# A change to a kernel

A Trainium2 kernel in Tile. Each change is traced through the code before it is run; then its result is given, and at the end why.

## The inputs

The reference program's inputs, by name, type and shape:

~~~text
x: float32 [4, 512, 512]
ctx_512: float32 [4, 512, 128]
L0_xattn_W_k: float32 [128, 128]
L0_xattn_b_k: float32 [128]
L0_xattn_ln_gamma: float32 [512]
L0_xattn_ln_beta: float32 [512]
L0_ffn_router_w: float32 [16, 512]
L0_ffn_e_bias: float32 [16]
L0_ffn_gate_up_proj: float32 [16, 384, 512]
L0_ffn_down_proj: float32 [16, 512, 192]
L0_ffn_shared_gate_w: float32 [192, 512]
L0_ffn_shared_up_w: float32 [192, 512]
L0_ffn_shared_down_w: float32 [512, 192]
L1_xattn_Wq: float32 [512, 512]
L1_xattn_Wkv_expand: float32 [1024, 128]
L1_xattn_Wout: float32 [512, 512]
L1_ffn_W1: float32 [2048, 512]
L1_ffn_W2: float32 [512, 2048]
~~~

## The kernel

This version passes the check below. Parts that the changes do not touch are left out, as marked.

~~~python
from contextlib import ExitStack, nullcontext
import itertools
import numpy as np
import concourse.bacc as bacc
import concourse.bass as bass
import concourse.tile as tile
from concourse import bass_utils, mybir
F32 = mybir.dt.float32
F16 = mybir.dt.float16
BF16 = mybir.dt.bfloat16
I32 = mybir.dt.int32
I16 = mybir.dt.int16
U32 = mybir.dt.uint32
AF = mybir.ActivationFunctionType
ALU = mybir.AluOpType
AX = mybir.AxisListType
PSUM = bass.MemoryType.PSUM
DRAM = bass.MemoryType.DRAM
P = 128
B = 4
S = 512
D = 512
C = 128
NT = 16
E = 16
TOPK = 4
I = 192
NBLK = 79
NMAIN = 72
PREP = 3
FILL = (4, 4)
LAG = 3
HOTV = 2
STEPS = NT + 10
STAGES = (("inv", 11), ("hot", 10), ("down", 9), ("h", 8), ("route", 8), ("up", 7), ("soft", 6), ("sim", 5), ("front", 0))
BANKS = {"f": ("f", 2), "s": ("f", 2), "tr": ("tr", 1), "h": ("d", 1), "u": ("u", 2), "d": ("d", 1)}
LOV = 1
LOM = 1
PRIO = {}
WSTB = 2
WS = 64.0
IWS = 1.0 / 64.0
class K:
    def __init__(self, tc, nc, a):
        self.tc, self.nc, self.a = tc, nc, a
    def split(self, hi, lo, src, scale=1.0):
        nc = self.nc
        if scale == 1.0:
            nc.scalar.copy(hi, src)
            nc.vector.tensor_tensor(lo, src, hi, ALU.subtract)
        else:
            nc.scalar.activation(hi, src, AF.Copy, scale=scale)
            nc.vector.scalar_tensor_tensor(lo, src, scale, hi, ALU.mult, ALU.subtract)
    def consts(self, pool, tmp):
        nc, a = self.nc, self.a
        self.idf = pool.tile([P, P], F32, name="idf")
        nc.sync.dma_start(self.idf, a["ident"])
        self.idh = pool.tile([P, P], F16, name="idh")
        nc.vector.tensor_copy(self.idh, self.idf)
        self.trib = pool.tile([P, P], BF16, name="trib")
        self.oneb = pool.tile([P, P], BF16, name="oneb")
        self.nhalf = pool.tile([P, 4], F32, name="nhalf")
        nc.vector.memset(self.oneb, 1.0)
        nc.vector.memset(self.nhalf, -0.5)
        self.onef = pool.tile([P, 32], F32, name="onef")
        nc.vector.memset(self.onef, 1.0)
        c = tmp.tile([P, 401], F32, name="con")
        nc.sync.dma_start(c, a["con"])
        nc.vector.tensor_copy(self.trib, c[:, 0:P])
        self.tric = pool.tile([E, E], F32, name="tric")
        nc.vector.tensor_tensor(self.tric, c[0:E, 0:E], self.idf[0:E, 0:E], ALU.add)
        self.iotah = pool.tile([P, 2 * P], F16, name="iotah")
        nc.vector.tensor_copy(self.iotah, c[:, P:3 * P])
        self.iota = pool.tile([P, E], F32, name="iota")
        nc.vector.tensor_copy(self.iota, c[:, P:P + E])
        self.tok = pool.tile([P, NT], F32, name="tok")
        nc.vector.tensor_copy(self.tok, c[:, 3 * P:3 * P + NT])
        self.iop = pool.tile([P, 1], F32, name="iop")
        nc.vector.tensor_copy(self.iop, c[:, 400:401])
        self.pad = pool.tile([P, 1], F32, name="pad")
        nc.vector.tensor_scalar(self.pad, self.iop, float(B * S + 1), None, ALU.add)
    def rsqrt(self, out, var, eps):
        n = var.shape[-1]
        self.nc.gpsimd.tensor_scalar(out, var, eps, None, ALU.add)
        self.nc.gpsimd.tensor_tensor(out, out, self.nhalf[:, 0:n], ALU.pow)
    def transpose4(self, psp, src, tag="tr", bufs=1):
        ps = psp.tile([P, 512], F32, name=tag, bufs=bufs)
        for k in range(4):
            self.nc.tensor.transpose(ps[:, k * P:(k + 1) * P], src[:, k * P:(k + 1) * P], self.idf)
        return ps
    def phase_a(self, wk, work, psp, prep, mid, front, w0_load, w1_load):
        nc, a = self.nc, self.a
        ld = nc.sync.dma_start
        self.T = {}
        self.fr, self.mid = front, mid
        self.load_x(0, work)
        w = self.wa = {}
        def weight(n, sh, src, pool=wk):
            w[n] = pool.tile(sh, F32, name=n)
            ld(w[n], src)
        weight("wk", [P, P], a["wkT"])
        weight("bk", [P, 1], a["bk"])
        self.load_x(1, work)
        self.load_x(2, work)
        weight("gam", [P, S], a["gamma"].broadcast_to([P, S]), mid)
        weight("bet", [P, S], a["beta"].broadcast_to([P, S]), mid)
        weight("eb", [P, E], a["ebias"].broadcast_to([P, E]))
        w["sgu"] = wk.tile([P, 4, 400], F32, name="sgu")
        w["sdw"] = wk.tile([P, 2, D], F32, name="sdw")
        zh = wk.tile([P, P], F16, name="zh")
        nc.gpsimd.memset(zh, 0.0)
        self.invp = psp.tile([P, 512], F32, name="inv", bufs=1)
        nc.tensor.matmul(self.invp[:, 0:2 * P], lhsT=zh, rhs=self.iotah, start=True, stop=False)
        self.cum = work.tile([P, 1, E], BF16, name="cum", bufs=3)
        nc.vector.memset(self.cum, 0.0)
        for j in range(STEPS):
            if j == 2:
                ld(w["sgu"], a["sgu"])
                ld(w["sdw"], a["sdn"])
            if j == 8:
                for d in self.acc:
                    ld(d[B * S:, :], a["zero"])
            for f, o in STAGES:
                if 0 <= j - o < NT:
                    self.prio(f, getattr(self, "a_" + f), j - o, work, psp)
            if j + 3 < NT:
                self.load_x(j + 3, work)
            for f in prep[PREP * j:PREP * (j + 1)]:
                self.prio("prep", f)
            if j == NT:
                w0_load()
            if j == NT + 6:
                w1_load()
        assert not any(k[0] in ("pq", "am") for k in self.T)
        for f in prep[PREP * STEPS:]:
            f()
    def prio(self, n, f, *args):
        d = PRIO.get(n, 0)
        self.tc.cur_priority -= d
        f(*args)
        self.tc.cur_priority += d
    def load_x(self, i, work):
        x = self.T["x", i] = self.fr.tile([P, D], F32, name="x", bufs=3)
        self.nc.sync.dma_start(x, self.a["x"][i // 4, i % 4 * P:(i % 4 + 1) * P, :])
        if i % 4 == 0:
            c = self.T["c", i // 4] = self.fr.tile([P, S], F32, name="cx", bufs=1)
            self.nc.sync.dma_start(c, self.a["ctxT"][i // 4])
    def bank(self, n):
        n, b = BANKS[n]
        return dict(name=n, bufs=b)
    def a_front(self, i, work, psp):
        nc, T, w = self.nc, self.T, self.wa
        mm = nc.tensor.matmul
        b, t = divmod(i, 4)
        x = T.pop(("x", i))
        mv = work.tile([P, 1, 2], F32, name="mva", bufs=4)
        self.stats(work, mv[:, 0, :], x, "a")
        rs, nb = self.norm_coef(work, mv, 1e-5, "a")
        if t == 0:
            ps = psp.tile([P, 512], F32, **self.bank("f"))
            mm(ps, lhsT=w["wk"], rhs=T.pop(("c", b)), start=True, stop=True)
            kT = T["kT", b] = self.mid.tile([P, S], F32, name="kT", bufs=2)
            nc.scalar.activation(kT, ps, AF.Identity, bias=w["bk"], scale=1.0)
            kv = T["kv", b] = self.fr.tile([P, 4, P], F32, name="kv", bufs=1)
            ps = self.transpose4(psp, kT, *self.bank("f").values())
            nc.scalar.copy(kv.rearrange("p k c -> p (k c)"), ps)
            T["pt", b] = self.fr.tile([P, 4, S], F32, name="pt", bufs=1)
        xn = self.fr.tile([P, D], F32, name="xn", bufs=2)
        nc.scalar.activation(xn, x, AF.Identity, bias=nb, scale=rs)
        ps = self.transpose4(psp, xn, *self.bank("f").values())
        pt = T["pt", b]
        nc.scalar.copy(pt[:, :, t * P:(t + 1) * P], ps.rearrange("p (k c) -> p k c", k=4))
        if t == 3:
            kv = T.pop(("kv", b))
            ps = psp.tile([P, 512], F32, **self.bank("f"))
            for k in range(4):
                mm(ps, lhsT=kv[:, k, :], rhs=pt[:, k, :], start=k == 0, stop=k == 3)
            oT = T["oT", b] = self.mid.tile([P, S], F32, name="oT", bufs=2)
            nc.scalar.copy(oT, ps)
    def a_sim(self, i, work, psp):
        nc, T = self.nc, self.T
        b, t = divmod(i, 4)
        sc = 512.0 ** -0.5
        xr = T["xr", i] = work.tile([P, D], F32, name="xr", bufs=3)
        nc.sync.dma_start(xr, self.a["x"][b, t * P:(t + 1) * P, :])
        ps = psp.tile([P, 512], F32, **self.bank("s"))
        nc.tensor.matmul(ps, lhsT=T["oT", b][:, t * P:(t + 1) * P], rhs=T["kT", b], start=True, stop=True)
        mv = work.tile([P, 1, 2], F32, name="mvb", bufs=4)
        self.stats(work, mv[:, 0, :], ps, "b")
        rs, nb = self.norm_coef(work, mv, 1e-6 / (sc * sc), "b")
        t1 = T["t1", i] = self.mid.tile([P, S], F32, name="t1", bufs=3)
        nc.scalar.activation(t1, ps, AF.Identity, bias=nb, scale=rs)
        nc.gpsimd.tensor_tensor(t1, t1, self.wa["gam"], ALU.mult)
    def a_soft(self, i, work, psp):
        nc, T = self.nc, self.T
        xr = T.pop(("xr", i))
        t1 = T.pop(("t1", i))
        mx = work.tile([P, 2], F32, name="mx", bufs=4)
        nc.vector.tensor_tensor_reduce(t1, t1, self.wa["bet"], -1.0, 3.0e38, ALU.add, ALU.min, accum_out=mx[:, 0:1])
        nc.scalar.activation(t1, t1, AF.Exp, bias=mx[:, 0:1], scale=-1.0, accum_out=mx[:, 1:2])
        ri = work.tile([P, 1], F32, name="ri", bufs=4)
        nc.vector.reciprocal(ri, mx[:, 1:2])
        nc.vector.scalar_tensor_tensor(xr, t1, ri, xr, ALU.mult, ALU.add)
        nc.sync.dma_start(self.acc[0][i * P:(i + 1) * P, :], xr)
        mv = work.tile([P, 1, 2], F32, name="mvc", bufs=4)
        self.stats(work, mv[:, 0, :], xr, "c")
        rs, nb = self.norm_coef(work, mv, 1e-5, "c")
        x1n = T["x1n", i] = work.tile([P, D], F32, name="x1n", bufs=3)
        nc.scalar.activation(x1n, xr, AF.Identity, bias=nb, scale=rs)
        nc.sync.dma_start(self.xnd[i * P:(i + 1) * P, 0:D], x1n)
    def a_up(self, i, work, psp):
        nc, T = self.nc, self.T
        ps = self.transpose4(psp, T.pop(("x1n", i)), *self.bank("tr").values())
        xt = work.tile([P, D], F32, name="xt", bufs=2)
        nc.scalar.copy(xt, ps)
        ps = psp.tile([P, 512], F32, **self.bank("u"))
        for k in range(4):
            nc.tensor.matmul(ps[:, 0:400], lhsT=xt[:, k * P:(k + 1) * P], rhs=self.wa["sgu"][:, k, :], start=k == 0, stop=k == 3)
        if i % 2 == 0:
            T["lg", i // 2] = work.tile([P, 2, E], F32, name="lg", bufs=2)
        nc.vector.tensor_scalar(T["lg", i // 2][:, i % 2, :], ps[:, 384:400], -1.0, 87.0, ALU.mult, ALU.min)
        th = work.tile([P, I], F32, name="th", bufs=1)
        nc.scalar.activation(th, ps[:, 0:I], AF.Tanh, scale=0.5)
        nc.vector.scalar_tensor_tensor(th, th, 1.0, ps[:, 0:I], ALU.add, ALU.mult)
        h = T["h", i] = work.tile([P, I], F32, name="h", bufs=2)
        nc.vector.scalar_tensor_tensor(h, ps[:, I:2 * I], 0.5, th, ALU.mult, ALU.mult)
    def a_h(self, i, work, psp):
        nc, T = self.nc, self.T
        h = T.pop(("h", i))
        ps = psp.tile([P, 2, P], F32, **self.bank("h"))
        nc.tensor.transpose(ps[:, 0, :], h[:, 0:P], self.idf)
        nc.tensor.transpose(ps[0:64, 1, :], h[:, P:I], self.idf)
        hs = T["hs", i] = work.tile([P, 2, P], F32, name="hs", bufs=2)
        nc.scalar.copy(hs[:, 0, :], ps[:, 0, :])
        nc.scalar.copy(hs[0:64, 1, :], ps[0:64, 1, :])
    def a_down(self, i, work, psp):
        nc, T = self.nc, self.T
        hs = T.pop(("hs", i))
        sdw = self.wa["sdw"]
        ps = psp.tile([P, 512], F32, **self.bank("d"))
        nc.tensor.matmul(ps, lhsT=hs[:, 0, :], rhs=sdw[:, 0, :], start=True, stop=False)
        nc.tensor.matmul(ps, lhsT=hs[0:64, 1, :], rhs=sdw[0:64, 1, :], start=False, stop=True)
        ys = work.tile([P, D], F32, name="ys", bufs=2)
        nc.scalar.copy(ys, ps)
        nc.sync.dma_start(self.acc[1][i * P:(i + 1) * P, :], ys)
    def a_route(self, i, work, psp):
        if i % 2:
            pj, qj = self.route(i - 1, self.T.pop(("lg", i // 2)), self.wa["eb"], work, psp)
            for t in range(2):
                self.T["pq", i - 1 + t] = [z[:, t * TOPK:(t + 1) * TOPK] for z in (pj, qj)]
            if i == NT - 1:
                for t in range(NT):
                    self.a_hot(t, work, psp)
                    self.a_inv(t, work, psp)
    def a_hot(self, i, work, psp):
        if ("pq", i) in self.T:
            pj, qj = self.T.pop(("pq", i))
            self.T["am", i] = self.hot(i, pj, work), qj
    def a_inv(self, i, work, psp):
        if ("am", i) in self.T:
            am, qj = self.T.pop(("am", i))
            self.invert(i, am, qj, work)
    def stats(self, work, mv, src, tag):
        st = work.tile([P, 6], F32, name="st" + tag, bufs=8)
        self.nc.vector.bn_stats(st, src)
        self.nc.vector.bn_aggr(mv, st)
    def norm_coef(self, work, mv, eps, tag):
        n = mv.shape[1]
        rs = work.tile([P, n], F32, name="rs" + tag, bufs=4)
        nb = work.tile([P, n], F32, name="nb" + tag, bufs=4)
        self.rsqrt(rs, mv[:, :, 1], eps)
        self.nc.vector.scalar_tensor_tensor(nb, mv[:, :, 0], -1.0, rs, ALU.mult, ALU.mult)
        return rs, nb
    def h_split(self, work, psp, h, hh, hl, tag, bufs):
        nc = self.nc
        ps = psp.tile([P, 512], F32, name=tag, bufs=bufs)
        nc.tensor.transpose(ps[:, 0:P], h[:, 0:P], self.idf)
        nc.tensor.transpose(ps[:, P:2 * P], h[:, P:2 * P], self.idf)
        self.split(hh.rearrange("p a c -> p (a c)"), hl.rearrange("p a c -> p (a c)"), ps[:, 0:2 * P])
    def gate(self, h, u, sil, scale):
        nc = self.nc
        nc.vector.scalar_tensor_tensor(h[:, 0:P], u[:, 0:P], scale, sil[:, 0:P], ALU.mult, ALU.mult)
        dup = lambda z: z[:, P:I].rearrange("p (o f) -> p o f", o=1).broadcast_to([P, 2, 64])
        nc.vector.scalar_tensor_tensor(h[:, P:2 * P].rearrange("p (o f) -> p o f", o=2), dup(u), scale, dup(sil), ALU.mult, ALU.mult)
    def down(self, ps, hh, hl, w0, w1, w2):
        mm = self.nc.tensor.matmul
        mm(ps, lhsT=hh[:, 0, :], rhs=w0, start=True, stop=False)
        mm(ps, lhsT=hl[:, 0, :], rhs=w0, start=False, stop=False)
        mm(ps, lhsT=hh[:, 0, :], rhs=w1, start=False, stop=False)
        mm(ps, lhsT=hh[:, 1, :], rhs=w2, start=False, stop=False)
        return mm(ps, lhsT=hl[0:64, 1, :], rhs=w2[0:64], start=False, stop=True)
    def prep_gu(self, st, e, i):
        h = self.guh[:, e].rearrange("p k c -> p (k c)")
        l = self.gul[:, e].rearrange("p k c -> p (k c)")
        s = slice(i * 512, (i + 1) * 512)
        f = st.tile([P, 512], F32, name="wst", bufs=WSTB)
        self.nc.sync.dma_start(f, self.a["gu"][e, :, s])
        self.split(h[:, s], l[:, s], f, WS)
    def prep_down(self, st, e):
        nc = self.nc
        w = st.tile([P, 3, D], F16, name="dst", bufs=2)
        f = st.tile([P, 2, D], F32, name="dwf", bufs=1)
        nc.sync.dma_start(f, self.a["dn"][e])
        if e % LOV:
            nc.scalar.activation(w[:, 0, :], f[:, 0, :], AF.Copy, scale=WS)
            nc.vector.scalar_tensor_tensor(w[:, 1, :], f[:, 0, :], WS, w[:, 0, :], ALU.mult, ALU.subtract)
        else:
            (nc.scalar.mul if LOM else nc.gpsimd.tensor_scalar_mul)(f[:, 0, :], f[:, 0, :], WS)
            nc.scalar.copy(w[:, 0, :], f[:, 0, :])
            nc.gpsimd.tensor_tensor(w[:, 1, :], f[:, 0, :], w[:, 0, :], ALU.subtract)
        nc.scalar.activation(w[:, 2, :], f[:, 1, :], AF.Copy, scale=WS)
        nc.vector.scalar_tensor_tensor(w[64:, 2, :], f[64:, 1, :], WS, w[64:, 2, :], ALU.mult, ALU.subtract)
        nc.sync.dma_start(self.dnd[:, :, e, :], w)
    def blocks(self, wk, work, psp):
        nc, a = self.nc, self.a
        iob = self.iop
        cumb = self.cum[:, 0, :]
        ps = psp.tile([P, 512], F32, name="sm", bufs=1)
        nc.tensor.matmul(ps[:, 0:E], lhsT=self.oneb, rhs=cumb, start=True, stop=True)
        nc.tensor.matmul(ps[0:E, E:E + 1], lhsT=cumb, rhs=self.oneb[:, 0:1], start=True, stop=True)
        bi = work.tile([P, E + 1], I32, name="bi")
        nc.vector.tensor_scalar(bi[:, 0:E], ps[:, 0:E], 63.5, 1.0 / 128.0, ALU.add, ALU.mult)
        nc.vector.tensor_scalar(bi[0:E, E:E + 1], ps[0:E, E:E + 1], 63.5, 1.0 / 128.0, ALU.add, ALU.mult)
        nbk = work.tile([P, E], F32, name="nbk")
        nc.vector.tensor_copy(nbk, bi[:, 0:E])
        n1 = work.tile([E, 1], F32, name="n1")
        nc.vector.tensor_copy(n1, bi[0:E, E:E + 1])
        tr = work.tile([E, E], BF16, name="tr16")
        nc.vector.tensor_scalar(tr, self.tric[0:E, 0:E], n1, None, ALU.mult)
        ps = psp.tile([P, 512], F32, name="sm", bufs=1)
        nc.tensor.matmul(ps[:, 0:E], lhsT=self.oneb[0:E, :], rhs=tr, start=True, stop=True)
        bend = work.tile([P, E], F32, name="bend")
        nc.vector.tensor_copy(bend, ps[:, 0:E])
        boff = work.tile([P, E], F32, name="boff")
        nc.vector.tensor_tensor(boff, bend, nbk, ALU.subtract)
        cmp = work.tile([P, E], F32, name="cmp")
        nc.vector.tensor_scalar(cmp, bend, iob, None, ALU.is_le)
        ebk = work.tile([P, 1], F32, name="ebk")
        nc.vector.tensor_reduce(ebk, cmp, AX.X, ALU.add)
        nc.vector.tensor_scalar(ebk, ebk, float(E - 1), None, ALU.min)
        ohb = work.tile([P, E], F32, name="ohb")
        nc.vector.tensor_scalar(ohb, self.iota, ebk, None, ALU.is_equal)
        q = work.tile([P, E], F32, name="q")
        v = work.tile([P, 2], F32, name="v")
# ... lines 345 to 347 left out
        dg = work.tile([P, 2, 80], BF16, name="dg", bufs=1)
        nc.vector.tensor_scalar(dg[:, 0, :], self.idf[:, 0:80], v[:, 1:2], None, ALU.mult)
        nc.vector.tensor_scalar(dg[:, 1, :], self.idf[:, 0:80], ebk, None, ALU.mult)
        inv = work.tile([P, 2 * P], F32, name="invs", bufs=1)
        nc.scalar.copy(inv, self.invp[:, 0:2 * P])
        ps = psp.tile([P, 512], F32, name="sm", bufs=1)
        nc.tensor.matmul(ps[:, 0:160], lhsT=self.oneb, rhs=dg.rearrange("p a c -> p (a c)"), start=True, stop=True)
        et = wk.tile([1, 80], I32, name="et")
        nc.vector.tensor_copy(et, ps[0:1, 80:160])
        self.ebc = wk.tile([P, 80], F32, name="ebc")
        nc.scalar.copy(self.ebc, ps[:, 80:160])
        sel = work.tile([P, 2, 80], F32, name="sel", bufs=1)
        for h in range(2):
            nc.vector.tensor_scalar(sel[:, h, :], ps[:, 0:80], -128.0 * h, self.iop, ALU.add, ALU.is_equal)
        ps = psp.tile([P, 512], F32, name="sm", bufs=1)
        for h in range(2):
            nc.tensor.matmul(ps[:, 0:80], lhsT=inv[:, h * P:(h + 1) * P], rhs=sel[:, h, :], start=h == 0, stop=h == 1)
        idx = wk.tile([P, 80], I32, name="idx")
        nc.vector.tensor_scalar(idx, ps[:, 0:80], -1.0, 0.0, ALU.add, ALU.max)
        t = work.tile([P, 80], F32, name="pd", bufs=1)
        nc.vector.tensor_scalar(t, ps[:, 0:80], 0.0, self.pad, ALU.is_equal, ALU.mult)
        dst = wk.tile([P, 80], I32, name="dst")
        nc.vector.scalar_tensor_tensor(dst, ps[:, 0:80], -1.0, t, ALU.add, ALU.add)
        self.et, self.idx, self.dst = et, idx, dst
        self.nblk = wk.tile([1, 1], I32, name="nblk")
        nc.vector.tensor_copy(self.nblk, bend[0:1, E - 1:E])
    def moe(self, gp, work, psp, lo, hi, fill=()):
        nc = self.nc
        st = {}
        def fetch(i):
            gx = gp.tile([P, D + E], F32, name="gx", bufs=4)
            nc.gpsimd.indirect_dma_start(
                out=gx, out_offset=None, in_=self.xnd,
                in_offset=bass.IndirectOffsetOnAxis(ap=self.idx[:, i:i + 1], axis=0),
                bounds_check=B * S - 1, oob_is_err=False)
            st["gx", i] = gx
        def turn(i):
            gx = st.pop(("gx", i))
            ps = self.transpose4(psp, gx, "tr", 2)
            du = work.tile([P, E], F32, name="du", bufs=2)
            wt = work.tile([P, 1], F32, name="wt", bufs=6)
            nc.vector.scalar_tensor_tensor(du, self.iota, self.ebc[:, i:i + 1], gx[:, D:D + E], ALU.is_equal, ALU.mult, accum_out=wt)
            st["wt", i] = wt
            xh = work.tile([P, D], F16, name="xh", bufs=3)
            xl = work.tile([P, D], F16, name="xl", bufs=3)
            self.split(xh, xl, ps)
            st["x", i] = xh, xl
        def up(i):
            xh, xl = st.pop(("x", i))
            with (self.tc.issue_after(st["mark", i - 2].ins) if i >= lo + 2 else nullcontext()):
                ev = nc.tensor.value_load(self.et[0:1, i:i + 1], min_val=0, max_val=E - 1)
            ps = psp.tile([P, 512], F32, name="gu", bufs=2)
# ... lines 400 to 406 left out
            sil = work.tile([P, I], F32, name="sil")
            nc.scalar.activation(sil, ps[:, 0:I], AF.Silu, scale=IWS)
            h = work.tile([P, 2 * P], F32, name="h")
            self.gate(h, ps[:, I:2 * I], sil, IWS)
            st["h", i] = h, ev
        def hturn(i):
            h, ev = st.pop(("h", i))
            hh = work.tile([P, 2, P], F16, name="hh")
            hl = work.tile([P, 2, P], F16, name="hl")
            self.h_split(work, psp, h, hh, hl, "ht", 1)
            st["hh", i] = hh, hl, ev
        def down(i):
            hh, hl, ev = st.pop(("hh", i))
            ps = psp.tile([P, 512], F32, name="y", bufs=2)
            w = [z[:, bass.ds(ev, 1), :].rearrange("p a c -> p (a c)") for z in self.dw]
            self.down(ps, hh, hl, w[0], w[1], w[2])
            y = work.tile([P, D], F32, name="ysb", bufs=3)
            wt = st.pop(("wt", i))
            if i % 2:
                nc.scalar.activation(y, ps, AF.Copy, scale=wt)
            else:
                nc.vector.tensor_scalar(y, ps, wt, None, ALU.mult)
            nc.gpsimd.indirect_dma_start(
                out=self.acc[i % 2], out_offset=bass.IndirectOffsetOnAxis(ap=self.dst[:, i:i + 1], axis=0),
                in_=y, in_offset=None, bounds_check=B * S + P - 1, oob_is_err=True, compute_op=ALU.add)
        for i in range(lo - 5, hi + 1):
            for f, o in ((fetch, 5), (turn, 2), (up, 1), (hturn, 0), (down, -1)):
                if lo <= i + o < hi:
                    f(i + o)
            if i % 4 == 0 and 0 <= i // 4 < len(fill):
                fill[i // 4]()
    def route(self, i, lg, eb, work, psp):
        nc = self.nc
        N = 2
        sg = work.tile([P, N, E], F32, name="sg", bufs=2)
        nc.scalar.activation(sg, lg, AF.Exp)
        nc.vector.tensor_scalar(sg, sg, 1.0, None, ALU.add)
        nc.vector.reciprocal(sg, sg)
        sb = work.tile([P, N, E], F32, name="sb", bufs=2)
        nc.vector.tensor_tensor(sb, sg, eb.rearrange("p (o e) -> p o e", o=1).broadcast_to([P, N, E]), ALU.add)
        ix = work.tile([P, N, 8], U32, name="ix", bufs=2)
        for t in range(N):
            m8 = work.tile([P, 8], F32, name="m8", bufs=4)
            nc.vector.max(m8, sb[:, t, :])
            nc.vector.max_index(ix[:, t, :], m8, sb[:, t, :])
        ef = work.tile([P, N, 4], F32, name="ef", bufs=2)
        nc.vector.tensor_copy(ef, ix[:, :, 0:4])
        oh = work.tile([P, 4 * N, E], BF16, name="oh", bufs=2)
        oh4 = oh.rearrange("p (t j) e -> p t j e", j=4)
        nc.vector.tensor_tensor(
            oh,
            ef.rearrange("p t (j o) -> p (t j) o", o=1).broadcast_to([P, 4 * N, E]),
            self.iota.rearrange("p (o e) -> p o e", o=1).broadcast_to([P, 4 * N, E]), ALU.is_equal)
        mk = work.tile([P, N, E], BF16, name="mk", bufs=2)
        with nc.allow_low_precision("0/1 counts are exact in bfloat16"):
            nc.vector.tensor_reduce(mk, oh.rearrange("p (t j) e -> p t e j", j=4), AX.X, ALU.add)
        ps = psp.tile([P, 512], F32, name="sm", bufs=1)
        ps = ps[:, 0:N * E].rearrange("p (t e) -> p t e", t=N)
        nc.tensor.matmul(ps, lhsT=self.trib, rhs=mk, start=True, stop=False)
        nc.tensor.matmul(ps, lhsT=self.oneb, rhs=self.cum.broadcast_to([P, N, E]), start=False, stop=False)
        nc.tensor.matmul(ps[:, 1, :], lhsT=self.oneb, rhs=mk[:, 0, :], start=False, stop=True)
        cum = work.tile([P, 1, E], BF16, name="cum", bufs=3)
        cu = work.tile([P, 1, E], BF16, name="cu", bufs=2)
# ... lines 470 to 472 left out
        tmp = work.tile([P, N, 4, E], F32, name="tmp", bufs=2)
        nc.vector.tensor_tensor(tmp, oh4, ps.rearrange("p t (o e) -> p t o e", o=1).broadcast_to([P, N, 4, E]), ALU.mult)
        rv = work.tile([P, 4 * N], F32, name="rv", bufs=2)
        nc.vector.tensor_reduce(rv, tmp, AX.X, ALU.add)
        ri = work.tile([P, 4 * N], I32, name="rki", bufs=2)
        nc.vector.tensor_scalar(ri, rv, -63.5, 1.0 / 128.0, ALU.add, ALU.mult)
        rh = work.tile([P, 4 * N], F32, name="rkh", bufs=2)
        nc.vector.tensor_copy(rh, ri)
        pj = work.tile([P, 4 * N], F32, name="pj", bufs=3)
        nc.vector.scalar_tensor_tensor(pj, rh, -128.0, rv, ALU.mult, ALU.add)
        qj = work.tile([P, 4 * N], F32, name="qj", bufs=3)
        nc.vector.scalar_tensor_tensor(qj, ef.rearrange("p t j -> p (t j)"), 16.0, rh, ALU.mult, ALU.add)
        gm = work.tile([P, N, E], F32, name="gm", bufs=2)
        nc.vector.tensor_tensor(gm, sg, mk, ALU.mult)
        cs = work.tile([P, N], F32, name="cs", bufs=2)
        nc.vector.tensor_reduce(cs, gm, AX.X, ALU.add)
        nc.vector.tensor_scalar(cs, cs, 1e-20, WS, ALU.add, ALU.mult)
        nc.vector.reciprocal(cs, cs)
        nc.vector.tensor_tensor(gm, gm, cs.rearrange("p (t o) -> p t o", o=1).broadcast_to([P, N, E]), ALU.mult)
        nc.sync.dma_start(self.xnd[i * P:(i + N) * P, D:D + E].rearrange("(t p) e -> p t e", p=P), gm)
        return pj, qj
    def hot(self, i, pj, work):
        am = []
        eng = self.nc.vector if i >= NT - HOTV else self.nc.gpsimd
        for j in range(TOPK):
            t = work.tile([P, P], F16, name="am", bufs=12)
            eng.tensor_scalar(t, self.iotah[:, 0:P], pj[:, j:j + 1], None, ALU.is_equal)
            am.append(t)
        return am
    def invert(self, i, am, qj, work):
        nc = self.nc
        for j in range(TOPK):
            bm = work.tile([P, 2 * P], F16, name="bm", bufs=4)
            nc.vector.tensor_scalar(bm, self.iotah, qj[:, j:j + 1], self.tok[:, i:i + 1], ALU.is_equal, ALU.mult)
            for h in range(2):
                nc.tensor.matmul(self.invp[:, h * P:(h + 1) * P], lhsT=bm[:, h * P:(h + 1) * P], rhs=am[j],
                                 start=False, stop=i == NT - 1 and j == TOPK - 1 and h == 1)
    def combine(self, b, work):
        nc = self.nc
        x = self.xs[b] = work.tile([P, 4, D], F32, name="x2", bufs=2)
        n = 4 if b else 1
        for t in range(0, 4, n):
            r = slice((b * 4 + t) * P, (b * 4 + t + n) * P)
            s0, s1 = [d[r, :].rearrange("(t p) d -> p t d", p=P) for d in self.acc]
            nc.sync.dma_start(x[:, t:t + n, :], s0)
            nc.gpsimd.dma_start(x[:, t:t + n, :], s1, accum_op=ALU.add)
    def ln_t(self, work, psp, x, hi, lo, tag, pst, bufs, n=4):
        nc = self.nc
        for i in range(0, 4, n):
            mv = work.tile([P, n, 2], F32, name="mv" + tag)
# ... lines 523 to 525 left out
            for t in range(n):
                xn = work.tile([P, D], F32, name="xn" + tag, bufs=1)
# ... lines 528 to 532 left out
    def ctx_in(self, b, work):
        cf = work.tile([P, S], F32, name="xnf", bufs=1)
        self.nc.sync.dma_start(cf, self.a["ctxT"][b])
        ch = work.tile([P, S], F16, name="ch", bufs=1)
        cl = work.tile([P, S], F16, name="cl", bufs=1)
        self.split(ch, cl, cf)
        return ch, cl
    def attn_kv(self, b, w, work, psp):
# ... lines 541 to 543 left out
        for g in range(4):
            gs = slice(g * P, (g + 1) * P)
            vs = slice(512 + g * P, 512 + (g + 1) * P)
            ps = psp.tile([P, 512], F32, name="ff", bufs=2)
# ... lines 548 to 550 left out
            kk = work.tile([P, 2, S], F16, name="kk", bufs=1)
# ... lines 552 to 554 left out
            ps = psp.tile([P, 4, P], F32, name="ff", bufs=2)
# ... lines 556 to 560 left out
            v = work.tile([P, 4, P], F32, name="vv", bufs=1)
# ... lines 562 to 564 left out
    def attn_in(self, b, work, psp):
        xh = work.tile([P, 4, S], F16, name="xh", bufs=1)
        xl = work.tile([P, 4, S], F16, name="xl", bufs=1)
        self.xq[b] = xh, xl
        return self.ln_t(work, psp, self.xs[b], xh, xl, "q", "tp", 2, 4 if b else 2)
    def attn_q(self, u, w, work, psp):
        nc = self.nc
# ... lines 572 to 575 left out
        kst = work.tile([97, 4, S], F16, name="kst", bufs=3)
        qst = work.tile([97, 4, S], F16, name="qst", bufs=3)
        v = work.tile([P, 4, P], F32, name="v", bufs=2)
# ... lines 579 to 582 left out
        ps = psp.tile([P, 512], F32, name="tp", bufs=2)
# ... lines 584 to 589 left out
        qq = work.tile([P, 2, S], F16, name="qq", bufs=2)
# ... lines 591 to 595 left out
    def max_half(self, u, h2, work, psp):
# ... lines 597 to 599 left out
        if h2 == 0:
            self.nm[u] = work.tile([P, 4, 4], F32, name="nm", bufs=3)
        nm = self.nm[u]
        def score(o, hh, qt):
            mm(o, lhsT=qst[0:96, hh, qt * P:(qt + 1) * P], rhs=kst[0:96, hh, 0:(qt + 1) * P], start=True, stop=True)
        def row(o, hh, qt):
            wd = (qt + 1) * P
            ms = work.tile([P, 512], BF16, name="ms", bufs=2)
            nc.vector.tensor_tensor_reduce(ms[:, 0:wd], o, self.cmask[:, 512 - wd:512], -1.0 / 64.0, 3.0e38, ALU.add, ALU.min, accum_out=nm[:, hh, qt:qt + 1])
        A, C = h2, h2 + 1
        for js in (((A, 3, 0),), ((A, 2, 128), (A, 0, 0)), ((C, 3, 0),), ((C, 2, 128), (C, 0, 0)), ((A, 1, 0), (C, 1, 256))):
            ps = psp.tile([P, 512], F32, name="s", bufs=3)
# ... lines 612 to 616 left out
    def max_row(self, u, work, psp):
        nc = self.nc
        qst = self.stk[u][1]
        m = work.tile([P, 16], F16, name="m", bufs=2)
        nc.vector.tensor_copy(m, self.nm.pop(u).rearrange("p a b -> p (a b)"))
        ps = psp.tile([P, P], F16, name="tp", bufs=2)
        nc.tensor.transpose(ps[0:16, :], m, self.idh)
        mt = work.tile([16, P], F16, name="mt", bufs=2)
        nc.scalar.copy(mt, ps[0:16, :])
        nc.sync.dma_start(qst[96:97, :, :].rearrange("o h (t c) -> o (h t) c", c=P), mt)
    def av_half(self, u, h2, work, psp):
# ... lines 628 to 634 left out
        pt = work.tile([P, 2560], F32, name="pt", bufs=2)
        def score(o, c0, hh, kt):
            wd = 512 - kt * P
            mm(o[:, c0 % 512:c0 % 512 + wd], lhsT=kst[:, hh, kt * P:(kt + 1) * P], rhs=qst[:, hh, kt * P:512], start=True, stop=True)
            self.loc[u][hh, kt] = pt[:, c0:c0 + wd]
        A, C = h2, h2 + 1
        sel = {1: (0, 2, 512), 2: (1024, 2, 128), 3: (1536, 2, 128), 4: (2048, 2, 256)}
        for i, js in enumerate((((0, A, 0),), ((0, C, 0),), ((128, A, 1), (0, A, 3)), ((128, C, 1), (0, C, 3)), ((0, A, 2), (256, C, 2)))):
            ps = psp.tile([P, 512], F32, name="s", bufs=3)
            for c0, hh, kt in js:
                score(ps, i * 512 + c0, hh, kt)
            nc.scalar.activation(pt[:, i * 512:(i + 1) * 512], ps, AF.Exp, scale=sc)
            if i in sel:
                c0, n, st = sel[i]
                ap = pt[:, c0:c0 + n * st].rearrange("p (n c) -> p n c", n=n)[:, :, 0:P]
                self.sel = nc.gpsimd.affine_select(out=ap, in_=ap, pattern=[[0, n], [1, P]], compare_op=ALU.is_ge, fill=0.0, base=0, channel_multiplier=-1).ins
            yield
    def av_end(self, u, work, psp):
# ... lines 653 to 657 left out
        if g == 0:
            self.ao[b] = [work.tile([P, 4, S], F16, name=n, bufs=1) for n in ("aoh", "aol")]
        ri = work.tile([P, 512], F32, name="ri", bufs=1)
        ps = psp.tile([P, 512], F32, name="tp", bufs=2)
        av = psp.tile([P, 512], F32, name="av", bufs=1)
        for o, w in ((ps, None), (av, v)):
            for kt in range(4):
                for hh in range(4):
                    hs = slice(hh * 32, (hh + 1) * 32)
                    mm(o[hs, kt * P:512], lhsT=self.onef if w is None else w[:, kt, hs], rhs=loc[hh, kt], start=kt == 0, stop=kt == 3)
        nc.vector.reciprocal(ri, ps)
        nc.vector.tensor_tensor(ri, av, ri, ALU.mult)
        self.split(self.ao[b][0][:, g, :], self.ao[b][1][:, g, :], ri)
        yield
    def attn_out(self, b, w, work, psp):
# ... lines 673 to 676 left out
        for t in range(4):
            ts = slice(t * P, (t + 1) * P)
            ps = psp.tile([P, 512], F32, name="tp", bufs=2)
# ... lines 680 to 686 left out
    def ffn(self, b, x, w, work, psp):
# ... lines 688 to 690 left out
        xh = work.tile([P, 4, S], F16, name="fxh", bufs=1)
        xl = work.tile([P, 4, S], F16, name="fxl", bufs=1)
        st = {}
        def hid(hf, c):
            hs = slice(hf * 256, hf * 256 + 256)
            qi = st["qi", hf, c] = work.tile([P, 4, 512], I16, name="qi", bufs=2)
            for fp in range(4):
                ps = psp.tile([P, 512], F32, name="ff", bufs=2)
                for i in range(2):
                    f = c * 8 + fp * 2 + i
                    o = ps[:, i * 256:(i + 1) * 256]
                    for k in range(4):
                        lw = w["w1"][:, k, f * P:(f + 1) * P]
                        mm(o, lhsT=lw, rhs=xh[:, k, hs], start=k == 0, stop=False)
                        mm(o, lhsT=lw, rhs=xl[:, k, hs], start=False, stop=k == 3 and not full)
                        if full:
                            mm(o, lhsT=w["w1l"][:, k, f * P:(f + 1) * P], rhs=xh[:, k, hs], start=False, stop=k == 3)
                nc.vector.tensor_scalar(qi[:, fp, :], ps, 10.0, None, ALU.mult)
                yield
        def act(hf, c):
            if c == 0:
                st[hf] = [work.tile([P, 16, 256], F16, name=n, bufs=1) for n in ("ath", "atl")]
            ga = work.tile([P, 4, 512], F32, name="ga", bufs=1)
            nc.scalar.activation(ga, st["qi", hf, c], AF.Gelu_apprx_tanh, scale=0.1)
            for fp in range(4):
                s = slice(c * 8 + fp * 2, c * 8 + fp * 2 + 2)
                hi, lo = [z[:, s, :].rearrange("p a c -> p (a c)") for z in st[hf]]
                nc.vector.tensor_copy(hi, ga[:, fp, :])
                nc.gpsimd.tensor_tensor(lo, ga[:, fp, :], hi, ALU.subtract)
        def outp(hf, t):
            ts = slice(t * P, (t + 1) * P)
            r = b * S + (hf * 2 + t) * P
            y = work.tile([P, D], F32, name="yo", bufs=1)
            nc.sync.dma_start(y, self.x3d[r:r + P, :])
            ps = psp.tile([P, 512], F32, name="ff", bufs=2)
            ath, atl = st[hf]
            for f in range(16):
                mm(ps, lhsT=ath[:, f, ts], rhs=w["w2"][:, f, :], start=f == 0, stop=False)
                mm(ps, lhsT=atl[:, f, ts], rhs=w["w2"][:, f, :], start=False, stop=f == 15 and not full)
                if full:
                    mm(ps, lhsT=ath[:, f, ts], rhs=w["w2l"][:, f, :], start=False, stop=f == 15)
# ... lines 732 to 749 left out
    def check_w(self, work, src, hi):
        nc = self.nc
        f = work.tile([P, 512], F32, name="wf", bufs=1)
        nc.sync.dma_start(f, src)
        du = work.tile([P, 512], BF16, name="ms", bufs=2)
        nc.vector.scalar_tensor_tensor(du, f, 1.0, hi, ALU.mult, ALU.not_equal, accum_out=self.neq[:, self.nneq:self.nneq + 1])
        self.nneq += 1
    def load_attn(self, wp, work):
        nc, a = self.nc, self.a
        w = self.w = {}
        for n, sh in (("kvh", [P, 1024]), ("kvl", [P, 1024]), ("qh", [P, 4, 512]), ("ql", [P, 4, 512]), ("oh", [P, 4, 512]), ("ol", [P, 4, 512])):
            w[n] = wp.tile(sh, F16, name="w_" + n)
        fl = lambda z: z.rearrange("p k n -> p (k n)")
        def step(src, hi, lo, s, scale):
            f = work.tile([P, 512], F32, name="wst", bufs=4)
            nc.sync.dma_start(f, src[:, s])
            self.split(hi[:, s], lo[:, s], f, scale)
# ... lines 767 to 771 left out
    def layer1(self, wp, work, psp):
        nc, a = self.nc, self.a
        w = self.w
        for n, sh in (("w1", [P, 4, 2048]), ("w2", [P, 16, 512])):
            w[n] = wp.tile(sh, F16, name="w_" + n)
        fl = lambda z: z.rearrange("p k n -> p (k n)")
        self.cmask = wp.tile([P, 512], F32, name="cmask")
        nc.sync.dma_start(self.cmask, a["cmask"])
        self.neq = wp.tile([P, 32], F32, name="neq")
        self.nneq = 0
        self.xs, self.xq, self.stk, self.nm, self.loc, self.ao = {}, {}, {}, {}, {}, {}
        N = 4 * B
        def run(g, n=None):
            for _ in g if n is None else zip(range(n), g):
                pass
        kv = itertools.chain(*[self.attn_kv(b, w, work, psp) for b in range(B)])
# ... lines 788 to 794 left out
        def filler():
            while True:
                if fill and next(fill[0], self) is self:
                    fill.pop(0)
                    continue
                yield
        ff = filler()
        for s in range(2 * N + 2):
# ... lines 803 to 805 left out
            if u < N:
                main.append(self.max_half(u, 2 * half, work, psp))
            late = self.av_half(u - 1, 2 * half, work, psp) if u else None
            if half == 0 and u + 1 < N:
                main.append(self.attn_q(u + 1, w, work, psp))
            if half == 1 and g == 2 and b + 1 < B:
                main.append(self.attn_in(b + 1, work, psp))
            if s < 8:
                main.append(kv)
            n = 0
            while main or late:
                if late and (n >= LAG or not main):
                    main.append(late)
                    late = None
                for m in list(main):
                    if m is kv and n >= 3 or next(m, self) is self:
                        main.remove(m)
                n += 1
                if n <= FILL[half]:
                    next(ff)
            if half:
                if u < N:
                    self.max_row(u, work, psp)
                if u:
                    run(self.av_end(u - 1, work, psp))
                    pb, pg = divmod(u - 1, 4)
                    if pg == 3:
                        run(self.attn_out(pb, w, work, psp))
                        fill.append(self.ffn(pb, self.xs[pb], w, work, psp))
            if half == 1 and 1 <= u < 5:
                with self.tc.issue_after(self.sel):
                    for n in ("w1", "w2"):
                        nc.gpsimd.dma_start(fl(w[n])[:, (u - 1) * 2048:u * 2048], a[n][:, (u - 1) * 2048:u * 2048])
            if half == 1 and u == 1:
                with self.tc.issue_after(self.sel):
                    self.combine(1, work)
            if half == 1 and g == 1 and u > 4 and b + 1 < B:
                self.combine(b + 1, work)
            if u >= 8:
# ... lines 845 to 849 left out
        nq = wp.tile([P, 1], F32, name="nq")
        nc.vector.tensor_reduce(nq, self.neq, AX.X, ALU.max)
        nqb = wp.tile([P, 1], BF16, name="nqb")
        nc.vector.tensor_scalar(nqb, nq, 0.0, None, ALU.is_gt)
        ps = psp.tile([P, 512], F32, name="ff", bufs=2)
        nc.tensor.matmul(ps[0:1, 0:1], lhsT=nqb, rhs=self.oneb[:, 0:1], start=True, stop=True)
        self.flag = wp.tile([1, 1], I32, name="flag")
        nc.vector.tensor_copy(self.flag, ps[0:1, 0:1])
        return w
    def exact_ffn(self, w, wp, work, psp):
        nc, a = self.nc, self.a
        for n, k in (("w1", 4), ("w2", 16)):
            w[n + "l"] = wp.tile(list(w[n].shape), F16, name="l_" + n)
            l = w[n + "l"].rearrange("p k n -> p (k n)")
            h = w[n].rearrange("p k n -> p (k n)")
            for i in range(0, 8192, 2048):
                f = work.tile([P, 2048], F32, name="ga", bufs=1)
                nc.sync.dma_start(f, a[n][:, i:i + 2048])
                nc.vector.tensor_tensor(l[:, i:i + 2048], f, h[:, i:i + 2048], ALU.subtract)
        for b in range(B):
            x = work.tile([P, 4, D], F32, name="x2", bufs=1)
# ... lines 871 to 873 left out
def build(tc, nc, a, out, dbg={}):
    k = K(tc, nc, a)
    with ExitStack() as top:
        pool = lambda st, name, bufs=1, **kw: st.enter_context(tc.tile_pool(name=name, bufs=bufs, **kw))
        cp = pool(top, "const")
        dr = pool(top, "dram", space=DRAM)
        with tc.tile_pool(name="tmp", bufs=1) as tmp:
            k.consts(cp, tmp)
        k.out = out
        k.acc = [dr.tile([B * S + P, D], F32, name=f"acc{i}") for i in range(2)]
        k.xnd = dr.tile([B * S, D + E], F32, name="xnd")
        k.x3d = dbg.get("x3") or dr.tile([B * S, D], F32, name="x3d")
        k.dnd = dr.tile([P, 3, E, D], F16, name="dnd")
        k.kd = dr.tile([4 * B, P, 2, S], F16, name="kd")
        k.qd = dr.tile([4 * B, P, 2, S], F16, name="qd")
        k.vd = dr.tile([4 * B, P, 4, P], F32, name="vd")
        with ExitStack() as moe:
            right = dict(side="right")
            gp = pool(moe, "gu", **right)
            k.guh = gp.tile([P, E, 4, 384], F16, name="guh")
            k.gul = gp.tile([P, E, 4, 384], F16, name="gul")
            k.dw = []
            def load_down(i, st):
                st.close()
                dp = pool(moe, f"dn{i}", **right)
                k.dw.append(dp.tile([P, E, D], F16, name=f"dw{i}"))
                for e in range(0, E, 4):
                    nc.sync.dma_start(k.dw[i][:, e:e + 4], k.dnd[:, i, e:e + 4])
            with ExitStack() as st:
                s1, s2 = ExitStack(), ExitStack()
                wk, work = pool(st, "wk"), pool(st, "wa", 2)
                stg = pool(st, "sa", 2)
                psp = pool(st, "pa", 2, space=PSUM)
                mid, front = pool(s1, "mi", 2), pool(s2, "fr", 2, **right)
                prep = [lambda e=e: k.prep_down(stg, e) for e in range(E)]
                gu = [lambda e=e, i=i: k.prep_gu(stg, e, i) for e in range(E) for i in range(3)]
                prep = [f for t in zip(prep, gu[0::3], gu[1::3]) for f in t] + gu[2::3]
                k.phase_a(wk, work, psp, prep, mid, front, lambda: load_down(0, s2), lambda: load_down(1, s1))
                k.blocks(cp, work, psp)
            wq = pool(top, "wq")
            load_down(2, ExitStack())
            with ExitStack() as st:
                work = pool(st, "wm", 2)
                psp = pool(st, "pm", 2, space=PSUM)
                k.moe(work, work, psp, 0, NMAIN, k.load_attn(wq, work))
                v = nc.values_load(k.nblk[0:1, 0:1], min_val=0, max_val=NBLK)
                with tc.If(v > NMAIN):
                    k.moe(work, work, psp, NMAIN, NBLK)
        with ExitStack() as st:
            wp = pool(st, "wp")
            with ExitStack() as s2:
                work = pool(s2, "wl", 2)
                psp = pool(s2, "pl", 2, space=PSUM)
                w = k.layer1(wp, work, psp)
            v = nc.values_load(k.flag[0:1, 0:1], min_val=0, max_val=P)
            with tc.If(v > 0):
                with ExitStack() as s2:
                    wl, work = pool(s2, "wx"), pool(s2, "wf", 1)
                    psp = pool(s2, "pf", 2, space=PSUM)
                    k.exact_ffn(w, wl, work, psp)
def layout(x, ctx_512, L0_xattn_W_k, L0_xattn_b_k, L0_xattn_ln_gamma, L0_xattn_ln_beta, L0_ffn_router_w, L0_ffn_e_bias, L0_ffn_gate_up_proj, L0_ffn_down_proj, L0_ffn_shared_gate_w, L0_ffn_shared_up_w, L0_ffn_shared_down_w, L1_xattn_Wq, L1_xattn_Wkv_expand, L1_xattn_Wout, L1_ffn_W1, L1_ffn_W2):
    c = np.ascontiguousarray
    def kc(w):
        return c(w.reshape(-1, P, w.shape[1]).transpose(1, 0, 2))
    def dn(w):
        t = w.T
        return np.stack([t[:P], np.concatenate([t[P:], t[P:]], 0)], 1)
# ... lines 941 to 943 left out
    return {
# ... lines 945 to 947 left out
        "bk": c(L0_xattn_b_k.reshape(C, 1)),
        "gamma": c(L0_xattn_ln_gamma.reshape(1, S)),
        "beta": c(L0_xattn_ln_beta.reshape(1, S)),
        "ebias": c(L0_ffn_e_bias.reshape(1, E)),
        "sgu": kc(np.concatenate([L0_ffn_shared_gate_w.T, L0_ffn_shared_up_w.T, L0_ffn_router_w.T], 1)),
        "gu": c(L0_ffn_gate_up_proj.transpose(0, 2, 1).reshape(E, 4, P, 2 * I).transpose(0, 2, 1, 3).reshape(E, P, 8 * I)),
        "dn": c(np.stack([dn(w) for w in L0_ffn_down_proj], 0)),
        "sdn": c(dn(L0_ffn_shared_down_w)),
        "wkv": c(L1_xattn_Wkv_expand.T),
        "wq": kc(L1_xattn_Wq.T).reshape(P, -1),
# ... lines 958 to 961 left out
        "con": np.concatenate([
            np.triu(np.ones((P, P), f), 1), np.tile(np.arange(2 * P, dtype=f), (P, 1)),
            np.arange(1, B * S + 1, dtype=f).reshape(NT, P).T, np.arange(P, dtype=f).reshape(P, 1)], 1),
        "cmask": m,
        "zero": np.zeros((P, D), np.float32),
        "k64": np.full((1, 4 * S), 64.0, np.float16),
    }
def kernel(**inputs):
    arrays = layout(**{n: np.asarray(v) for n, v in inputs.items()})
    nc = bacc.Bacc("TRN2", target_bir_lowering=False, num_devices=1)
    a = {n: nc.dram_tensor("in_" + n, v.shape, mybir.dt.from_np(v.dtype), kind="ExternalInput").ap() for n, v in arrays.items()}
    out = nc.dram_tensor("out_0_dram", [B * S, D], F32, kind="ExternalOutput").ap()
    with tile.TileContext(nc, schedule_with_timeline_sim=True) as tc:
        build(tc, nc, a, out)
    r = bass_utils.run_bass_kernel_spmd(nc, [{"in_" + n: v for n, v in arrays.items()}], core_ids=[0])
    return np.asarray(r.results[0]["out_0_dram"]).reshape(B, S, D)
~~~

## The check

Each version is built for the chip and then run in the instruction-level simulator with its race detector on. The run must end, and the outputs must be finite and agree with the reference within bounds. A version can fail by a data race, a semaphore race, a deadlock, NaN or inf, wrong values, a read of memory that it has not written, or a refusal by the build. The simulator fills memory that was never written with NaN and refuses most reads of bytes that still belong to an earlier tile. Tile gives a tile its slot at its first write; tiles of one tag take their slots in the order in which the code first writes them, while other ready work may be reordered; a deadlock over slots is found when the kernel is built. The race detector takes semaphore waits and drains, with what follows from them, as order. Queue order serves between TensorE's matmuls and transposes, except in the row-tile case below; on another engine it does not order a compute instruction's write after an earlier compute instruction's read, whatever the distance. It also counts as data races, when nothing orders them, two engines on one PSUM bank and 32-partition quadrant, reads included; two matmuls from different row tiles of one tiling mode into one bank and quadrant; and two Pool instructions in which different Q7 cores both read or both write the same 16 partitions, the cores being counted from each operand's start partition. A wait on an engine's compute instruction covers its earlier compute instructions. Most reads of SBUF or PSUM bytes last written under another tensor's name are refused, padding included.

## Change 1, to the kernel above

~~~diff
--- before.py
+++ after.py
@@ -35,6 +35,10 @@
 STAGES = (("inv", 11), ("hot", 10), ("down", 9), ("h", 8), ("route", 8), ("up", 7), ("soft", 6), ("sim", 5), ("front", 0))
 BANKS = {"f": ("f", 2), "s": ("f", 2), "tr": ("tr", 1), "h": ("d", 1), "u": ("u", 2), "d": ("d", 1)}
 LOV = 1
+GJ = 2
+SJ = 4
+XE = 0
+PREP0 = 2
 LOM = 1
 PRIO = {}
 WSTB = 2
@@ -64,6 +68,8 @@
         nc.vector.memset(self.nhalf, -0.5)
         self.onef = pool.tile([P, 32], F32, name="onef")
         nc.vector.memset(self.onef, 1.0)
+        warm = tmp.tile([P, 1], F32, name="warm")
+        nc.scalar.activation(warm, self.onef[:, 0:1], AF.Exp)
         c = tmp.tile([P, 401], F32, name="con")
         nc.sync.dma_start(c, a["con"])
         nc.vector.tensor_copy(self.trib, c[:, 0:P])
@@ -102,9 +108,6 @@
         weight("bk", [P, 1], a["bk"])
         self.load_x(1, work)
         self.load_x(2, work)
-        weight("gam", [P, S], a["gamma"].broadcast_to([P, S]), mid)
-        weight("bet", [P, S], a["beta"].broadcast_to([P, S]), mid)
-        weight("eb", [P, E], a["ebias"].broadcast_to([P, E]))
         w["sgu"] = wk.tile([P, 4, 400], F32, name="sgu")
         w["sdw"] = wk.tile([P, 2, D], F32, name="sdw")
         zh = wk.tile([P, P], F16, name="zh")
@@ -114,25 +117,31 @@
         self.cum = work.tile([P, 1, E], BF16, name="cum", bufs=3)
         nc.vector.memset(self.cum, 0.0)
         for j in range(STEPS):
-            if j == 2:
+            if j == GJ:
+                weight("gam", [P, S], a["gamma"].broadcast_to([P, S]), mid)
+                weight("bet", [P, S], a["beta"].broadcast_to([P, S]), mid)
+            if j == SJ:
                 ld(w["sgu"], a["sgu"])
                 ld(w["sdw"], a["sdn"])
+                weight("eb", [P, E], a["ebias"].broadcast_to([P, E]))
             if j == 8:
                 for d in self.acc:
                     ld(d[B * S:, :], a["zero"])
+            if XE and j + 3 < NT:
+                self.load_x(j + 3, work)
             for f, o in STAGES:
                 if 0 <= j - o < NT:
                     self.prio(f, getattr(self, "a_" + f), j - o, work, psp)
-            if j + 3 < NT:
+            if not XE and j + 3 < NT:
                 self.load_x(j + 3, work)
-            for f in prep[PREP * j:PREP * (j + 1)]:
+            for f in prep[max(PREP * (j - PREP0), 0):max(PREP * (j - PREP0 + 1), 0)]:
                 self.prio("prep", f)
             if j == NT:
                 w0_load()
             if j == NT + 6:
                 w1_load()
         assert not any(k[0] in ("pq", "am") for k in self.T)
-        for f in prep[PREP * STEPS:]:
+        for f in prep[PREP * (STEPS - PREP0):]:
             f()
     def prio(self, n, f, *args):
         d = PRIO.get(n, 0)
~~~

### Trace

1. The diff, hunk by hunk.
 - Constants: `GJ = 2`, `SJ = 4`, `XE = 0`, `PREP0 = 2` are added.
 - `consts`: a [P,1] F32 tile `warm` in `tmp`, and one ScalarE `Exp` from `self.onef[:, 0:1]` into it.
 - `phase_a`, head: the three `weight` calls for `gam`, `bet` (pool `mid`) and `eb` (pool `wk`) leave.
 - Loop: `gam` and `bet` are loaded at j == 2. `sgu` and `sdw` move from j == 2 to j == 4, followed by `eb`.
 - Loop: `load_x(j + 3)` gets a copy ahead of the stages under `XE`; the old one gains `not XE`.
 - Loop: the `prep` slice moves two steps later, and the tail slice becomes `prep[PREP * (STEPS - PREP0):]`. This touches `guh`, `gul`, `dnd` and the tags `wst`, `dst`, `dwf`.

2. `warm`. Its input is written by `nc.vector.memset(self.onef, 1.0)` directly before, under its own name, and Tile orders the cross-engine read. The output is 4 bytes per partition in SBUF, F32, legal for ScalarE, with no later reader. `tmp` closes after `consts`; the tile release depends on its accessor, so later tenants wait for it. exp(1) is finite. The next ScalarE work is unrelated to `warm`. Growth is at most one padded slot in a short-lived pool. Closed.

3. `gam`, `bet`. Is any read ahead of the load? `a_sim` reads `self.wa["gam"]`, and stage `sim` has offset 5, so i = 0 runs at j = 5. `a_soft` reads `bet` from j = 6. Both DMAs are issued at j = 2. `mid` stays open until `w1_load` at j == 22, and `a_soft(15)` falls at j = 21. The names and pool are as before, so the space is as before. First-write order inside `mid` changes only between different tags, since `gam` and `bet` each have one tile. `load_down(1, s1)` at j = 22 comes after the last `gam` and `bet` readers in program order. The lines `weight(..., mid)` at j == 2 close this.

4. `sgu`, `sdw`, `eb`. `a_up` reads `sgu` first at j = 7 (offset 7, i = 0), and `a_down` reads `sdw` at j = 9. The loads are at j == 4. `eb` goes to `self.route`, called by `a_route` for odd i, first i = 1 at j = 9. The key `w["eb"]` exists from j = 4. The source `ebias` broadcast repeats a DMA source, which the Trainium skill permits on its DMA page ("DMA: Bandwidth & Descriptors": a source may repeat). Closed.

5. `load_x`. With `XE = 0`, the first condition is false and the second reduces to `j + 3 < NT`, so the position is the old one. Tag `x` has 3 slots: `x(j+3)` takes the slot of `x(j)`, which `a_front(j)` has already read. Nothing changes.

6. The slice arithmetic of `prep`, with PREP = 3 and PREP0 = 2.
 - j = 0: max(-6,0) : max(-3,0) = 0:0, empty.
 - j = 1: max(-3,0) : max(0,0) = 0:0, empty.
 - j = 2: 0:3.
 - j = 10: 24:27.
 - j = 16: 42:45.
 - j = 17: 45:48.
 - j = 23: 63:66.
 The list has 16 + 16 + 16 interleaved entries plus 16 of `gu[2::3]`, 64 in all, so index 63 runs at j = 23. The tail slice starts at 3 * 24 = 72 and is empty. No entry is lost or run twice, and `guh`/`gul` are complete before `moe`. `stg` belongs to the outer `st` stack, so entries at j = 22 and 23 still have their pool.

7. The consumers of what `prep` writes. The list is built by `prep = [f for t in zip(prep, gu[0::3], gu[1::3]) for f in t] + gu[2::3]`, so `prep_down(e)` sits at index 3e:
 - e = 0 at index 0, now j = 2;
 - e = 14 at index 42, now j = 16;
 - e = 15 at index 45, now j = 17.
 Before the change index 45 was in slice 45:48 at j = 15.
 `prep_down(e)` ends with `nc.sync.dma_start(self.dnd[:, :, e, :], w)`, the only printed writer of `dnd`.
 The reader is `load_down`: `for e in range(0, E, 4): nc.sync.dma_start(k.dw[i][:, e:e + 4], k.dnd[:, i, e:e + 4])`. `w0_load()` is called at `j == NT`, that is j = 16, after that step's slice.
 Question: are all 16 experts of `dnd` written by then? After slice 42:45, experts 0 to 14 have been issued; expert 15 has not. The fourth DMA of `load_down(0)` reads `dnd[:, 0, 12:16]`, including expert 15's 512 halves on each row. Its writer comes one trip later.

8. Can Tile's scheduling rescue this? Dependencies are taken from the access history in the order the code issues instructions. The load at j = 16 comes first, so the write at j = 17 is a write after that read and is held behind it. Expert 15's write cannot be moved ahead. The DMA therefore reads bytes of the DRAM tile `dnd` that nothing has written, on every schedule. There is no runtime condition: the DMA is unconditional, whether or not expert 15 receives tokens. It is not a data race, since the pair is ordered, only in the wrong direction.

9. What follows from the read. `dnd` is a DRAM pool tile with no initial contents, so expert 15's bytes are the simulator's NaN fill. Unrefused, they would land in `dw0[:, 15]`, and the routed `down` matmuls for expert 15 would put NaN in `acc`. The unwritten read comes before that.

10. The other two down loads. `load_down(1, s1)` at j = 22 follows j = 17, so all 16 experts are written. `load_down(2, ExitStack())` is after `phase_a`. Both are sound. Also `front`, closed at j = 16: `a_front(15)` ran at j = 15 and no `x` load follows j = 12. Sound.

11. Slots for the moved preparation. `dst` (2), `dwf` (1) and `wst` (2) cycle in the same order as before; each tile's last reader sits in the same function call that creates it, so no tile waits on a later one. No deadlock shows.

12. Weighing. The moved weight loads, the `Exp` warm-up and the slice bounds all close. One fault is certain on every schedule: `w0_load` stays at j == 16 while `prep_down(15)` has slipped to j == 17, so the load of `dw0` reads expert 15's part of `dnd` before any write. The forecast is a failure by a read of never-written memory. The nearest alternative is the same fault being reported as NaN.

Verdict before the run: it reads memory that it has not written, or goes out of bounds (chance of passing: 3 in 100).

### Result

The version produced NaN or inf.

~~~text
NonfiniteError: dnd_96 has 65536 nan elements, 25%
~~~

## Trying a fix

Steps 7 to 9 found this. `dnd_96` is `dnd`; the 65536 NaN elements are expert 15's 128 x 512, 25% of the 128 x 4 x 512 that the fourth load reads. `w0_load` must follow `prep_down(15)`; moving it keeps the `PREP0 = 2` delay.

~~~diff
--- before.py
+++ after.py
@@ -137,5 +137,5 @@
             for f in prep[max(PREP * (j - PREP0), 0):max(PREP * (j - PREP0 + 1), 0)]:
                 self.prio("prep", f)
-            if j == NT:
+            if j == NT + 1:
                 w0_load()
             if j == NT + 6:
~~~

At j = 17 the slice 45:48 issues `prep_down(15)` before `w0_load`, so each read of `dnd[:, 0]` follows its writer. `w1_load` stays at j = 22 and still opens after `dn0`, so the pool order holds. The pool `front` closes one step later, and nothing printed opens a pool between, so the space totals should stay. The remaining risk is a fault in the moved weight loads or the `Exp` that the NaN hid. Chance of passing: 93 in 100.

The patched version passed the check.

The pass confirms that issuing `w0_load` at `NT + 1` cures the fault and that the NaN hid no second one that the check finds; the patched version was not run on a chip. It adds no order beyond the write before the read. The load of `dw0` and the release of `front` come one step later. `PREP0 = 1` would also serve by count, untested, at the cost of half the delay.

## Why change 1 failed

The rule comes from how Tile records dependencies: a DMA traced before its producer is ordered ahead of it and reads what was there. Before the change the last `prep_down` was issued at j = 15, one trip before the load. A chip would be harmed as well (not run): `dw0` would take stale DRAM bytes for expert 15 and feed them to the routed down matmuls for any token sent there.

The trace in hindsight. Steps 7 and 8 decided it and hold: the count of trips, and the rule that the scheduler cannot move the write ahead of the earlier read. The run named the fault by its NaN content, which step 12 listed as the nearest alternative to its forecast, and it bears out step 9 on the fill. The deciding steps rested on no left-out line. The trace named no second fault, and the patched version, which keeps the other parts of the change, showed none.

To carry over. When a change delays a list of producer calls inside a loop, recompute the trip in which the last producer needed by each fixed-trip consumer falls, here `prep_down(15)` against `w0_load` at `j == NT`; checking that every entry still runs is not enough.
